# A change to a kernel

A Trainium2 kernel in Tile for eight cores. Each change is traced through the code before it is run; then its result is given, and at the end why.

## The inputs

From the reference program:

~~~python
kernel_name = 'mk_recurrent_d1_jaxref_r4_265dea'
~~~

The reference program's inputs, by name, type and shape, before any split over the cores:

~~~text
L0_attn_x: bfloat16 [8, 512, 256]
L0_attn_W_qkv: bfloat16 [256, 768]
L0_attn_b_qkv: bfloat16 [768]
L0_attn_W_proj: bfloat16 [256, 256]
L0_attn_b_proj: bfloat16 [256]
L0_ffn_gate_w: bfloat16 [7, 256]
L0_ffn_expert_bias: bfloat16 [7]
L0_ffn_sw1: bfloat16 [256, 256]
L0_ffn_sb1: bfloat16 [256]
L0_ffn_sw2: bfloat16 [256, 256]
L0_ffn_sb2: bfloat16 [256]
L0_ffn_rw1: bfloat16 [7, 256, 256]
L0_ffn_rb1: bfloat16 [7, 256]
L0_ffn_rw2: bfloat16 [7, 256, 256]
L0_ffn_rb2: bfloat16 [7, 256]
~~~

## The kernel

This version passes the check below.

~~~python
import concourse.bass as bass
import concourse.tile as tile
from concourse import mybir
from concourse.libnrt import (
    PhysicalAddress,
    get_dma_mask_from_physical,
    logical_to_physical_core_id,
)
from concourse.masks import make_identity
F32 = mybir.dt.float32
BF16 = mybir.dt.bfloat16
AF = mybir.ActivationFunctionType
ALU = mybir.AluOpType
AX = mybir.AxisListType
PSUM = bass.MemoryType.PSUM
DRAM = bass.MemoryType.DRAM
DIAGS = [0, 1, 2, 4, 8, 16, 32, 64, 128, 256]
ND = 10
NEG = -1.0e30
POOL_PRODUCTS = [(0, 0), (0, 1), (1, 9), (1, 0), (1, 1)]
def input_shard_spec():
    return {"L0_attn_x": (("core_a", "core_b", "hbm"), None, None)}
def kernel(tc: tile.TileContext, ins: dict, outs: list) -> None:
    nc = tc.nc
    V, A, P, T, S = nc.vector, nc.scalar, nc.gpsimd, nc.tensor, nc.sync
    x_d = ins["L0_attn_x"]
    wqkv_d, bqkv_d = ins["L0_attn_W_qkv"], ins["L0_attn_b_qkv"]
    wp_d, bp_d = ins["L0_attn_W_proj"], ins["L0_attn_b_proj"]
    gate_d, eb_d = ins["L0_ffn_gate_w"], ins["L0_ffn_expert_bias"]
    sw1_d, sb1_d = ins["L0_ffn_sw1"], ins["L0_ffn_sb1"]
    sw2_d, sb2_d = ins["L0_ffn_sw2"], ins["L0_ffn_sb2"]
    rw1_d, rb1_d = ins["L0_ffn_rw1"], ins["L0_ffn_rb1"]
    rw2_d, rb2_d = ins["L0_ffn_rw2"], ins["L0_ffn_rb2"]
    out_d = outs[0]
    with (
        tc.tile_pool(name="const", bufs=1) as cp,
        tc.tile_pool(name="work", bufs=1) as wp,
        tc.tile_pool(name="rot", bufs=2) as rp,
        tc.tile_pool(name="dram", bufs=1, space=DRAM) as dp,
        tc.tile_pool(name="psg", bufs=3, space=PSUM) as pg,
        tc.tile_pool(name="psh", bufs=3, space=PSUM) as ph,
        tc.tile_pool(name="pso", bufs=2, space=PSUM) as po,
        tc.manual_schedule(
            engines={
                mybir.EngineType.Activation,
                mybir.EngineType.DVE,
                mybir.EngineType.Pool,
                mybir.EngineType.SP,
                mybir.EngineType.PE,
            }
        ),
    ):
        x = wp.tile([128, 4, 256], BF16, name="x")
        xv = x_d[0].rearrange("(b p) c -> p b c", p=128)
        grow = cp.tile([14, 128], BF16, name="grow")
        rows = cp.tile([20, 128], BF16, name="rows")
        wqkv = cp.tile([128, 2, 768], BF16, name="wqkv")
        wqkv_v = wqkv_d.rearrange("(k p) n -> p k n", p=128)
        w1 = cp.tile([128, 16, 256], BF16, name="w1")
        w2 = cp.tile([128, 16, 256], BF16, name="w2")
        wpr = cp.tile([128, 2, 256], BF16, name="wpr")
        bvb = cp.tile([128, 2], BF16, name="bvb")
        rw1v = rw1_d.rearrange("e (k p) h -> p (e k) h", p=128)
        rw2v = rw2_d.rearrange("e (k p) h -> p (e k) h", p=128)
        S.dma_start(out=x[:, 0:2], in_=xv[:, 0:2])
        S.dma_start(out=x[:, 2:4], in_=xv[:, 2:4])
        S.dma_start(out=grow[:], in_=gate_d.rearrange("e (k p) -> (e k) p", p=128))
        S.dma_start(out=wqkv[:, 0], in_=wqkv_v[:, 0])
        S.dma_start(out=wqkv[:, 1], in_=wqkv_v[:, 1])
        S.dma_start(out=rows[0:4], in_=bqkv_d[0:512].rearrange("(r p) -> r p", p=128))
        S.dma_start(out=w1[:, 14:16], in_=sw1_d.rearrange("(k p) h -> p k h", p=128))
        S.dma_start(out=w1[:, 0:6], in_=rw1v[:, 0:6])
        with nc.allow_non_contiguous_dma("256 bias elements"):
            for a in range(2):
                S.dma_start(
                    out=bvb[:, a : a + 1],
                    in_=bqkv_d[512:768].rearrange("(h a d o) -> a d h o", a=2, d=8, o=1)[a],
                )
        for a in range(2):
            S.dma_start(
                out=wpr[:, a], in_=wp_d.rearrange("(h a d) c -> a d h c", a=2, d=8)[a]
            )
        S.dma_start(out=w1[:, 6:14], in_=rw1v[:, 6:14])
        S.dma_start(out=w2[:, 14:16], in_=sw2_d.rearrange("(k p) h -> p k h", p=128))
        S.dma_start(out=w2[:, 0:14], in_=rw2v[:, 0:14])
        b2 = cp.tile([128, 256], BF16, name="b2")
        bp = cp.tile([128, 256], BF16, name="bp")
        ident = cp.tile([128, 128], BF16, name="ident")
        V.memset(ident[:], 0.0)
        P.affine_select(
            out=ident[:],
            in_=ident[:],
            pattern=[[-1, 128]],
            compare_op=ALU.not_equal,
            fill=1.0,
            base=0,
            channel_multiplier=1,
        )
        ident = ident[:]
        ebias = cp.tile([128, 7], BF16, name="ebias")
        P.dma_start(out=ebias[:], in_=eb_d[:].partition_broadcast(128))
        P.dma_start(out=rows[4:18], in_=rb1_d.rearrange("e (k p) -> (e k) p", p=128))
        P.dma_start(out=rows[18:20], in_=sb1_d[:].rearrange("(k p) -> k p", p=128))
        warm = cp.tile([128, 512], BF16, name="warm")
        V.memset(warm[:], 0.0)
        eps = cp.tile([128, 1], F32, name="eps")
        V.memset(eps[:], 1e-5)
        dummy = cp.tile([128, 1], F32, name="dummy")
        A.activation(out=dummy[:], in_=eps[:], func=AF.Sqrt)
        ones = cp.tile([128, 128], BF16, name="ones")
        V.memset(ones[:], 1.0)
        kT = wp.tile([128, 2, 768], BF16, name="kT")
        V.memset(kT[:, :, 0:256], 0.0)
        vs = wp.tile([128, 8, 4, 256], BF16, name="vs")
        V.memset(vs[0:64, 5:8, 0, :], 0.0)
        v_dr = dp.tile([520, 256], BF16, name="v_dr")
        S.dma_start(out=v_dr[0:8], in_=warm[0:8, 0:256])
        V.memset(b2[:], 0.0)
        V.memset(bp[:], 0.0)
        S.dma_start(out=b2[0:7], in_=rb2_d[:, :])
        S.dma_start(out=b2[7:8], in_=sb2_d[:].rearrange("(o c) -> o c", o=1))
        S.dma_start(out=bp[0:1], in_=bp_d[:].rearrange("(o c) -> o c", o=1))
        L = wp.tile([128, 4, 8], F32, name="L")
        comb = wp.tile([128, 4, 8], BF16, name="comb")
        V.memset(L[:], NEG)
        combT = wp.tile([128, 512], BF16, name="combT")
        V.memset(combT[:], 0.0)
        V.memset(comb[:], 1.0)
        warm_ps = ph.tile([128, 512], F32, name="warm_ps", tag="h")
        for _ in range(5):
            T.matmul(warm_ps[:], lhsT=warm[:, 0:128], rhs=warm[:], start=True, stop=True)
        hsel = cp.tile([128, 8], BF16, name="hsel")
        P.memset(hsel[:], 1.0)
        P.affine_select(
            out=hsel[:], in_=hsel[:], pattern=[[-16, 8]], compare_op=ALU.is_ge,
            fill=0.0, base=0, channel_multiplier=1,
        )
        P.affine_select(
            out=hsel[:], in_=hsel[:], pattern=[[16, 8]], compare_op=ALU.is_ge,
            fill=0.0, base=15, channel_multiplier=-1,
        )
        maskn = cp.tile([128, 2, ND, 16], BF16, name="maskn")
        P.memset(maskn[:], 0.0)
        for i, d in enumerate(DIAGS):
            if d == 0:
                continue
            if d >= 128:
                P.memset(maskn[:, 0 : (2 if d == 256 else 1), i], NEG)
            else:
                P.affine_select(
                    out=maskn[:, 0, i],
                    in_=maskn[:, 0, i],
                    pattern=[[0, 16]],
                    compare_op=ALU.is_ge,
                    fill=NEG,
                    base=-d,
                    channel_multiplier=1,
                )
        stats = wp.tile([128, 4, 6], F32, name="stats")
        mv = wp.tile([128, 4, 2], F32, name="mv")
        rstd = wp.tile([128, 4], F32, name="rstd")
        xn = wp.tile([128, 4, 256], BF16, name="xn")
        xT = wp.tile([128, 2, 512], BF16, name="xT")
        xnT = wp.tile([128, 2, 512], BF16, name="xnT")
        cols = cp.tile([128, 20], F32, name="cols")
        gT = cp.tile([128, 7, 2], BF16, name="gT")
        bv = cp.tile([128, 2], F32, name="bv")
        xT_ps = po.tile([128, 2, 512], BF16, name="xT_ps", tag="f")
        for b in range(4):
            for k in range(2):
                T.transpose(
                    xT_ps[:, k, b * 128 : (b + 1) * 128], x[:, b, k * 128 : (k + 1) * 128], ident
                )
        g_ps = po.tile([128, 14], BF16, name="g_ps", tag="f")
        T.transpose(g_ps[:], grow[:], ident[0:14, 0:14])
        T.matmul(warm_ps[:], lhsT=warm[:, 0:128], rhs=warm[:], start=True, stop=True)
        rsd = [slice(0, 2), slice(2, 4)]
        def root(g):
            A.activation(out=rstd[:, rsd[g]], in_=mv[:, rsd[g], 1], func=AF.Sqrt, bias=eps[:])
        def normalize(g):
            V.reciprocal(out=rstd[:, rsd[g]], in_=rstd[:, rsd[g]])
            for b in (2 * g, 2 * g + 1):
                V.tensor_scalar(
                    out=xn[:, b],
                    in0=x[:, b],
                    scalar1=mv[:, b, 0:1],
                    scalar2=rstd[:, b : b + 1],
                    op0=ALU.subtract,
                    op1=ALU.mult,
                )
        def transpose_xn(g):
            xnT_ps = pg.tile([128, 2, 256], BF16, name="xnT_ps", tag="g")
            for b in range(2):
                for k in range(2):
                    T.transpose(
                        xnT_ps[:, k, b * 128 : (b + 1) * 128],
                        xn[:, g * 2 + b, k * 128 : (k + 1) * 128],
                        ident,
                    )
            V.tensor_copy(out=xnT[:, :, g * 256 : (g + 1) * 256], in_=xnT_ps[:])
        V.bn_stats(out=stats[:, 0], in_=x[:, 0])
        V.bn_stats(out=stats[:, 1], in_=x[:, 1])
        V.bn_aggr(out=mv[:, 0], in_=stats[:, 0])
        V.bn_aggr(out=mv[:, 1], in_=stats[:, 1])
        root(0)
        V.bn_stats(out=stats[:, 2], in_=x[:, 2])
        normalize(0)
        V.bn_stats(out=stats[:, 3], in_=x[:, 3])
        V.bn_aggr(out=mv[:, 2], in_=stats[:, 2])
        V.bn_aggr(out=mv[:, 3], in_=stats[:, 3])
        A.copy(out=xT[:, 0], in_=xT_ps[:, 0])
        A.copy(out=gT[:].rearrange("p e k -> p (e k)"), in_=g_ps[:])
        A.copy(out=xT[:, 1], in_=xT_ps[:, 1])
        root(1)
        transpose_xn(0)
        normalize(1)
        lg_ps = po.tile([128, 5, 7], F32, name="lg_ps", tag="f")
        for b in range(4):
            for k in range(2):
                T.matmul(
                    lg_ps[:, b],
                    lhsT=xT[:, k, b * 128 : (b + 1) * 128],
                    rhs=gT[:, :, k],
                    start=k == 0,
                    stop=k == 1,
                )
        for k in range(2):
            T.matmul(lg_ps[:, 4], lhsT=ones[:], rhs=gT[:, :, k], start=k == 0, stop=k == 1)
        lg = wp.tile([128, 5, 7], F32, name="lg")
        r1 = wp.tile([128, 4, 7], F32, name="r1")
        r2 = wp.tile([128, 4, 7], F32, name="r2")
        m8 = wp.tile([128, 4, 8], F32, name="m8")
        th = wp.tile([128, 4], F32, name="th")
        wt = wp.tile([128, 4], F32, name="wt")
        bc47 = lambda ap: ap.unsqueeze(2).to_broadcast([128, 4, 7])
        A.copy(out=lg[:], in_=lg_ps[:])
        A.activation(out=dummy[:], in_=eps[:], func=AF.Gelu)
        P.tensor_tensor(
            out=r1[:],
            in0=lg[:, 4].unsqueeze(1).to_broadcast([128, 4, 7]),
            in1=bc47(mv[:, :, 0]),
            op=ALU.mult,
        )
        P.tensor_tensor(out=r1[:], in0=lg[:, 0:4], in1=r1[:], op=ALU.subtract)
        P.tensor_tensor(out=r1[:], in0=r1[:], in1=bc47(rstd[:]), op=ALU.mult)
        P.tensor_tensor(
            out=L[:, :, 0:7],
            in0=r1[:],
            in1=ebias[:].unsqueeze(1).to_broadcast([128, 4, 7]),
            op=ALU.add,
        )
        qT = wp.tile([128, 2, 512], BF16, name="qT")
        cols_ps = po.tile([128, 20], BF16, name="cols_ps", tag="f")
        T.transpose(cols_ps[:], rows[:], ident[0:20, 0:20])
        def project_v(h):
            ps = ph.tile([128, 2, 256], F32, name="v_ps", tag="h")
            for j in range(2):
                b = h * 2 + j
                for k in range(2):
                    T.matmul(
                        ps[:, j],
                        lhsT=xnT[:, k, b * 128 : (b + 1) * 128],
                        rhs=wqkv[:, k, 512:768],
                        start=k == 0,
                        stop=k == 1,
                    )
            return ps
        def keep_v(h, ps):
            A.copy(
                out=vs[:, 0, h * 2 : h * 2 + 2].rearrange("p j (d h) -> p j d h", h=16),
                in_=ps[:].rearrange("p j (h d) -> p j d h", d=16),
            )
        def project_qk(which, h):
            ps = pg.tile([128, 2, 256], F32, name="qk_ps", tag="g")
            for a in range(2):
                for k in range(2):
                    c0 = which * 256 + a * 128
                    T.matmul(
                        ps[:, a],
                        lhsT=wqkv[:, k, c0 : c0 + 128],
                        rhs=xnT[:, k, h * 256 : (h + 1) * 256],
                        start=k == 0,
                        stop=k == 1,
                    )
            for a in range(2):
                bcol = cols[:, which * 2 + a : 1 + which * 2 + a]
                if which == 0:
                    A.activation(
                        out=qT[:, a, h * 256 : (h + 1) * 256],
                        in_=ps[:, a],
                        func=AF.Identity,
                        bias=bcol,
                    )
                else:
                    V.tensor_scalar(
                        out=kT[:, a, (h + 1) * 256 : (h + 2) * 256],
                        in0=ps[:, a],
                        scalar1=bcol,
                        scalar2=None,
                        op0=ALU.add,
                    )
        v0 = project_v(0)
        V.tensor_copy(out=cols[:], in_=cols_ps[:])
        transpose_xn(1)
        for b in range(4):
            V.max(out=m8[:, b], in_=L[:, b])
        V.tensor_tensor(out=th[:], in0=m8[:, :, 0], in1=m8[:, :, 1], op=ALU.subtract)
        project_qk(0, 0)
        project_qk(1, 0)
        A.activation(out=th[:], in_=th[:], func=AF.Tanh, scale=0.5)
        keep_v(0, v0)
        project_qk(0, 1)
        project_qk(1, 1)
        keep_v(1, project_v(1))
        V.tensor_tensor(out=r1[:], in0=L[:, :, 0:7], in1=bc47(m8[:, :, 0]), op=ALU.is_ge)
        V.tensor_tensor(out=r2[:], in0=L[:, :, 0:7], in1=bc47(m8[:, :, 1]), op=ALU.is_ge)
        V.tensor_scalar(
            out=wt[:], in0=th[:], scalar1=-0.5, scalar2=0.5, op0=ALU.mult, op1=ALU.add
        )
        V.tensor_tensor(out=r1[:], in0=r1[:], in1=bc47(th[:]), op=ALU.mult)
        V.tensor_tensor(out=r2[:], in0=r2[:], in1=bc47(wt[:]), op=ALU.mult)
        V.tensor_copy(out=bv[:], in_=bvb[:])
        V.tensor_tensor(out=comb[:, :, 0:7], in0=r1[:], in1=r2[:], op=ALU.add)
        def shift_v(i):
            d = DIAGS[i]
            if d < 16:
                S.dma_start(
                    out=vs[:, i],
                    in_=v_dr[8 - d : 520 - d].rearrange("(b p) c -> p b c", p=128),
                )
            else:
                S.dma_start(out=vs[d:128, i], in_=vs[0 : 128 - d, 0])
                S.dma_start(out=vs[0:d, i, 1:4], in_=vs[128 - d : 128, 0, 0:3])
        sc = []
        for g in range(2):
            sc_g = pg.tile([128, 2, ND, 16], F32, name="sc", tag="g")
            sc.append(sc_g)
        T.matmul(
            sc[0][:].rearrange("p b d h -> p (b d h)"),
            lhsT=ident,
            rhs=maskn[:].rearrange("p b d h -> p (b d h)"),
            start=True,
            stop=False,
            skip_group_check=True,
        )
        prods = {}
        def product(g, i):
            d = DIAGS[i]
            lo = max(g * 256, d // 128 * 128)
            hi = (g + 1) * 256
            on_pool = (g, i) in POOL_PRODUCTS
            pr = rp.tile([128, 2, 256], BF16, name="pr", tag="prp" if on_pool else "pr", bufs=6)
            (P if on_pool else V).tensor_tensor(
                out=pr[:, :, 0 : hi - lo],
                in0=qT[:, :, lo:hi],
                in1=kT[:, :, 256 + lo - d : 256 + hi - d],
                op=ALU.mult,
            )
            prods[g, i] = pr, lo, hi
        def score(g, i):
            if (g, i) not in prods:
                product(g, i)
            pr, lo, hi = prods[g, i]
            for b in range(lo // 128, hi // 128):
                for a in range(2):
                    T.matmul(
                        sc[g][:, b - g * 2, i, a * 8 : (a + 1) * 8],
                        lhsT=pr[:, a, b * 128 - lo : (b + 1) * 128 - lo],
                        rhs=hsel[:],
                        start=g > 0,
                        stop=True,
                        skip_group_check=True,
                    )
        hT = wp.tile([128, 8, 2, 512], BF16, name="hT")
        bc = wp.tile([128, 7, 512], BF16, name="bc")
        def first_layer(e, j):
            bcol = 18 if e == 7 else 4 + 2 * e
            ps = ph.tile([128, 512], F32, name="h_ps", tag="h")
            for k in range(2):
                T.matmul(
                    ps[:],
                    lhsT=w1[:, 2 * e + k, j * 128 : (j + 1) * 128],
                    rhs=xnT[:, k],
                    start=k == 0,
                    stop=k == 1,
                )
            A.activation(
                out=hT[:, e, j], in_=ps[:], func=AF.Gelu, bias=cols[:, bcol + j : bcol + j + 1]
            )
        def gate(e, engine):
            engine.tensor_tensor(
                out=hT[:, e],
                in0=hT[:, e],
                in1=bc[:, e].unsqueeze(1).to_broadcast([128, 2, 512]),
                op=ALU.mult,
            )
        sxs = []
        def before_exp(g):
            mx = rp.tile([128, 2, 16], F32, name="mx", tag="mx")
            V.tensor_reduce(
                out=mx[:], in_=sc[g][:].rearrange("p b d h -> p b h d"), axis=AX.X, op=ALU.max
            )
            sx = rp.tile([128, 2, ND, 16], F32, name="sx", tag="sx")
            V.tensor_tensor(
                out=sx[:],
                in0=sc[g][:],
                in1=mx[:].unsqueeze(2).to_broadcast([128, 2, ND, 16]),
                op=ALU.subtract,
            )
            sxs.append(sx)
        for i in POOL_PRODUCTS:
            product(*i)
        cT_ps = po.tile([8, 512], BF16, name="cT_ps", tag="f")
        comb_dr = dp.tile([7, 512], BF16, name="comb_dr")
        S.dma_start(out=v_dr[8:520].rearrange("(b p) c -> p b c", p=128), in_=vs[:, 0])
        shift_v(7)
        shift_v(6)
        def load_bc(lo, hi):
            S.dma_start(
                out=bc[:, lo:hi].rearrange("p e t -> p (e t)"),
                in_=comb_dr[lo:hi].rearrange("e t -> (e t)").partition_broadcast(128),
            )
        first_layer(7, 0)
        for b in range(4):
            T.transpose(cT_ps[:, b * 128 : (b + 1) * 128], comb[:, b], ident)
        A.copy(out=combT[0:8], in_=cT_ps[:])
        S.dma_start(out=comb_dr[:], in_=combT[0:7])
        shift_v(5)
        shift_v(1)
        shift_v(2)
        load_bc(0, 2)
        shift_v(3)
        load_bc(2, 4)
        shift_v(4)
        load_bc(4, 7)
        for i in (2, 3, 4, 5, 6, 7, 8):
            product(0, i)
        for i in (2, 3):
            product(1, i)
        score(0, 2)
        score(0, 3)
        score(0, 0)
        first_layer(7, 1)
        score(0, 4)
        score(0, 5)
        score(0, 6)
        first_layer(0, 0)
        score(0, 7)
        score(0, 8)
        score(0, 1)
        before_exp(0)
        first_layer(0, 1)
        for i in (4, 5, 6, 7, 8):
            product(1, i)
        score(1, 2)
        score(1, 3)
        first_layer(1, 0)
        score(1, 9)
        score(1, 4)
        first_layer(1, 1)
        score(1, 5)
        score(1, 6)
        first_layer(2, 0)
        score(1, 7)
        score(1, 8)
        score(1, 0)
        score(1, 1)
        before_exp(1)
        first_layer(2, 1)
        gate(1, P)
        gate(2, P)
        gate(0, V)
        wn = wp.tile([128, 4, ND, 16], BF16, name="wn")
        for g in range(2):
            A.activation(out=sxs[g][:], in_=sxs[g][:], func=AF.Exp, scale=0.25)
        for g in range(2):
            sx = sxs[g]
            sm = rp.tile([128, 2, 16], F32, name="sm", tag="sm")
            V.tensor_reduce(
                out=sm[:], in_=sx[:].rearrange("p b d h -> p b h d"), axis=AX.X, op=ALU.add
            )
            V.reciprocal(out=sm[:], in_=sm[:])
            V.tensor_tensor(
                out=wn[:, g * 2 : g * 2 + 2],
                in0=sx[:],
                in1=sm[:].unsqueeze(2).to_broadcast([128, 2, ND, 16]),
                op=ALU.mult,
            )
        avT = wp.tile([128, 2, 512], BF16, name="avT")
        s_all = []
        tsls = [slice(b * 128, (b + 1) * 128) for b in range(4)]
        def weighted_values(b):
            prod = rp.tile([128, ND, 256], BF16, name="prod", tag="prod", bufs=4)
            wb = lambda i0, i1: (
                wn[:, b, i0:i1].unsqueeze(2).to_broadcast([128, i1 - i0, 16, 16])
            )
            v4 = lambda ap: ap.rearrange("p i (d h) -> p i d h", h=16)
            for i0, i1 in ((0, 4), (4, 8)):
                V.tensor_tensor(
                    out=v4(prod[:, i0:i1]), in0=v4(vs[:, i0:i1, b]), in1=wb(i0, i1), op=ALU.mult
                )
            V.tensor_tensor(out=prod[:, 0:4], in0=prod[:, 0:4], in1=prod[:, 4:8], op=ALU.add)
            terms = [0, 1, 2, 3]
            for i, back in ((8, 1), (9, 2)):
                if b >= back:
                    terms.append(i)
                    V.tensor_tensor(
                        out=v4(prod[:, i : i + 1]),
                        in0=v4(vs[:, 0:1, b - back]),
                        in1=wb(i, i + 1),
                        op=ALU.mult,
                    )
            prods[b] = prod, terms
        def sum_values(b):
            prod, terms = prods[b]
            ps = pg.tile([128, 2, 128], F32, name="av_ps", tag="g")
            for a in range(2):
                for i in terms:
                    T.matmul(
                        ps[:, a],
                        lhsT=prod[:, i, a * 128 : (a + 1) * 128],
                        rhs=ident,
                        start=i == 0,
                        stop=i == terms[-1],
                    )
            for a in range(2):
                A.activation(
                    out=avT[:, a, tsls[b]], in_=ps[:, a], func=AF.Identity, bias=bv[:, a : a + 1]
                )
        def project_out(b):
            s_ps = (pg if b == 3 else ph).tile(
                [128, 256], F32, name="s_ps", tag="g" if b == 3 else "h"
            )
            for a in range(2):
                T.matmul(
                    s_ps[:], lhsT=avT[:, a, tsls[b]], rhs=wpr[:, a], start=a == 0, stop=False
                )
            T.matmul(s_ps[:], lhsT=ones[:], rhs=bp[:], start=False, stop=True)
            s_all.append(s_ps)
        o = wp.tile([128, 4, 256], BF16, name="o")
        every = wp.tile([128, 4, 8, 256], BF16, name="every")
        f_all = []
        def open_second(h):
            f_ps = po.tile([128, 2, 256], F32, name="f_ps", tag="f")
            f_all.append(f_ps)
            for j in range(2):
                T.matmul(
                    f_ps[:, j],
                    lhsT=combT[:, tsls[h + 2 * j]],
                    rhs=b2[:],
                    start=j == 0,
                    stop=False,
                    skip_group_check=True,
                )
        def second_layer(experts, blocks):
            for e in experts:
                for b in blocks:
                    for j in range(2):
                        T.matmul(
                            f_all[b % 2][:, b // 2],
                            lhsT=hT[:, e, j, tsls[b]],
                            rhs=w2[:, 2 * e + j],
                            start=False,
                            stop=e == 6 and j == 1,
                            skip_group_check=True,
                        )
        def finish_block(b):
            gl = rp.tile([128, 256], F32, name="gl", tag="gl")
            A.activation(out=gl[:], in_=f_all[b % 2][:, b // 2], func=AF.Silu)
            V.tensor_tensor(out=gl[:], in0=s_all[b][:], in1=gl[:], op=ALU.mult)
            V.tensor_tensor(out=o[:, b], in0=gl[:], in1=x[:, b], op=ALU.add)
        every_block = range(4)
        open_second(0)
        open_second(1)
        second_layer((7,), every_block)
        first_layer(3, 0)
        first_layer(3, 1)
        first_layer(4, 0)
        second_layer((0,), every_block)
        first_layer(4, 1)
        second_layer((1,), (0, 1))
        first_layer(5, 0)
        second_layer((1,), (2, 3))
        first_layer(5, 1)
        weighted_values(0)
        gate(3, P)
        gate(4, P)
        sum_values(0)
        first_layer(6, 0)
        second_layer((2,), every_block)
        first_layer(6, 1)
        A.activation(out=dummy[:], in_=eps[:], func=AF.Silu)
        project_out(0)
        weighted_values(1)
        sum_values(1)
        gate(5, V)
        gate(6, V)
        second_layer((3,), every_block)
        project_out(1)
        weighted_values(2)
        weighted_values(3)
        second_layer((4, 5, 6), (0,))
        finish_block(0)
        second_layer((4, 5, 6), (1,))
        finish_block(1)
        sum_values(2)
        second_layer((4, 5, 6), (2,))
        project_out(2)
        finish_block(2)
        sum_values(3)
        second_layer((4, 5, 6), (3,))
        project_out(3)
        finish_block(3)
        out_v = out_d.rearrange("r (b p) c -> b p r c", p=128)
        with tc.collective(
            replica_groups=[list(range(8))], shared_outs=[every[:]], sems=4
        ) as cc:
            for arm in tc.SwitchCoreId([mybir.EngineType.Pool, mybir.EngineType.SP], n=128):
                rank = arm.logical % 8
                lead = logical_to_physical_core_id(
                    arm.logical - rank, arm.node_id_4, trn_type="TRN2"
                )
                pa = PhysicalAddress.from_phys(lead)
                if rank == 0:
                    cc.wait_entry_barrier(synchronizes=[every[:]])
                for b in range(4):
                    if rank:
                        cc.remote_dma(
                            every[:, b, rank],
                            o[:, b],
                            remote_sem=cc.sems[b],
                            pid=pa.pnc,
                            routing_id=pa.rid,
                            dma_engine_mask=get_dma_mask_from_physical(arm.pa.phys, lead),
                        )
                    else:
                        total = 0
                        for r in range(1, 8):
                            src = logical_to_physical_core_id(
                                arm.logical + r, arm.node_id_4, trn_type="TRN2"
                            )
                            total += get_dma_mask_from_physical(src, lead).bit_count()
                        S.dma_start(out=out_v[b, :, 0], in_=o[:, b])
                        cc.wait_inc(cc.sems[b], total, acquire=[every[:, b]])
                        S.dma_start(out=out_v[b, :, 1:8], in_=every[:, b, 1:8])
~~~

## The check

Each version is built for the chip and then run in the instruction-level simulator with its race detector on. The run must end, and the outputs must be finite and agree with the reference within bounds. A version can fail by a data race, a semaphore race, a deadlock, NaN or inf, wrong values, a read of memory that it has not written, or a refusal by the build. The simulator fills memory that was never written with NaN and refuses most reads of bytes that still belong to an earlier tile. Tile gives a tile its slot at its first write; tiles of one tag take their slots in the order in which the code first writes them, while other ready work may be reordered; a deadlock over slots is found when the kernel is built.

## Change 1, to the kernel above

~~~diff
--- before.py
+++ after.py
@@ -67,9 +67,15 @@
         S.dma_start(out=grow[:], in_=gate_d.rearrange("e (k p) -> (e k) p", p=128))
         S.dma_start(out=wqkv[:, 0], in_=wqkv_v[:, 0])
         S.dma_start(out=wqkv[:, 1], in_=wqkv_v[:, 1])
+        v_dr = dp.tile([520, 256], BF16, name="v_dr")
+        warm = cp.tile([128, 512], BF16, name="warm")
+        V.memset(warm[:], 0.0)
+        S.dma_start(out=v_dr[0:8], in_=warm[0:8, 0:256])
         S.dma_start(out=rows[0:4], in_=bqkv_d[0:512].rearrange("(r p) -> r p", p=128))
         S.dma_start(out=w1[:, 14:16], in_=sw1_d.rearrange("(k p) h -> p k h", p=128))
         S.dma_start(out=w1[:, 0:6], in_=rw1v[:, 0:6])
+        S.dma_start(out=w1[:, 6:14], in_=rw1v[:, 6:14])
+        S.dma_start(out=w2[:, 14:16], in_=sw2_d.rearrange("(k p) h -> p k h", p=128))
         with nc.allow_non_contiguous_dma("256 bias elements"):
             for a in range(2):
                 S.dma_start(
@@ -80,8 +86,6 @@
             S.dma_start(
                 out=wpr[:, a], in_=wp_d.rearrange("(h a d) c -> a d h c", a=2, d=8)[a]
             )
-        S.dma_start(out=w1[:, 6:14], in_=rw1v[:, 6:14])
-        S.dma_start(out=w2[:, 14:16], in_=sw2_d.rearrange("(k p) h -> p k h", p=128))
         S.dma_start(out=w2[:, 0:14], in_=rw2v[:, 0:14])
         b2 = cp.tile([128, 256], BF16, name="b2")
         bp = cp.tile([128, 256], BF16, name="bp")
@@ -101,8 +105,6 @@
         P.dma_start(out=ebias[:], in_=eb_d[:].partition_broadcast(128))
         P.dma_start(out=rows[4:18], in_=rb1_d.rearrange("e (k p) -> (e k) p", p=128))
         P.dma_start(out=rows[18:20], in_=sb1_d[:].rearrange("(k p) -> k p", p=128))
-        warm = cp.tile([128, 512], BF16, name="warm")
-        V.memset(warm[:], 0.0)
         eps = cp.tile([128, 1], F32, name="eps")
         V.memset(eps[:], 1e-5)
         dummy = cp.tile([128, 1], F32, name="dummy")
@@ -113,13 +115,8 @@
         V.memset(kT[:, :, 0:256], 0.0)
         vs = wp.tile([128, 8, 4, 256], BF16, name="vs")
         V.memset(vs[0:64, 5:8, 0, :], 0.0)
-        v_dr = dp.tile([520, 256], BF16, name="v_dr")
-        S.dma_start(out=v_dr[0:8], in_=warm[0:8, 0:256])
         V.memset(b2[:], 0.0)
         V.memset(bp[:], 0.0)
-        S.dma_start(out=b2[0:7], in_=rb2_d[:, :])
-        S.dma_start(out=b2[7:8], in_=sb2_d[:].rearrange("(o c) -> o c", o=1))
-        S.dma_start(out=bp[0:1], in_=bp_d[:].rearrange("(o c) -> o c", o=1))
         L = wp.tile([128, 4, 8], F32, name="L")
         comb = wp.tile([128, 4, 8], BF16, name="comb")
         V.memset(L[:], NEG)
@@ -249,6 +246,9 @@
             in1=ebias[:].unsqueeze(1).to_broadcast([128, 4, 7]),
             op=ALU.add,
         )
+        P.dma_start(out=b2[0:7], in_=rb2_d[:, :])
+        P.dma_start(out=b2[7:8], in_=sb2_d[:].rearrange("(o c) -> o c", o=1))
+        P.dma_start(out=bp[0:1], in_=bp_d[:].rearrange("(o c) -> o c", o=1))
         qT = wp.tile([128, 2, 512], BF16, name="qT")
         cols_ps = po.tile([128, 20], BF16, name="cols_ps", tag="f")
         T.transpose(cols_ps[:], rows[:], ident[0:20, 0:20])
@@ -421,6 +421,7 @@
                 in_=comb_dr[lo:hi].rearrange("e t -> (e t)").partition_broadcast(128),
             )
         first_layer(7, 0)
+        first_layer(7, 1)
         for b in range(4):
             T.transpose(cT_ps[:, b * 128 : (b + 1) * 128], comb[:, b], ident)
         A.copy(out=combT[0:8], in_=cT_ps[:])
@@ -440,7 +441,6 @@
         score(0, 2)
         score(0, 3)
         score(0, 0)
-        first_layer(7, 1)
         score(0, 4)
         score(0, 5)
         score(0, 6)
@@ -460,11 +460,11 @@
         first_layer(1, 1)
         score(1, 5)
         score(1, 6)
+        score(1, 0)
+        score(1, 1)
         first_layer(2, 0)
         score(1, 7)
         score(1, 8)
-        score(1, 0)
-        score(1, 1)
         before_exp(1)
         first_layer(2, 1)
         gate(1, P)
@@ -577,35 +577,37 @@
         first_layer(3, 1)
         first_layer(4, 0)
         second_layer((0,), every_block)
-        first_layer(4, 1)
-        second_layer((1,), (0, 1))
-        first_layer(5, 0)
-        second_layer((1,), (2, 3))
-        first_layer(5, 1)
         weighted_values(0)
         gate(3, P)
+        first_layer(4, 1)
         gate(4, P)
+        second_layer((1,), (0,))
+        first_layer(5, 0)
+        second_layer((1,), (1,))
+        first_layer(5, 1)
+        second_layer((1,), (2,))
+        gate(5, P)
+        first_layer(6, 0)
+        second_layer((1,), (3,))
         sum_values(0)
-        first_layer(6, 0)
-        second_layer((2,), every_block)
         first_layer(6, 1)
         A.activation(out=dummy[:], in_=eps[:], func=AF.Silu)
+        second_layer((2,), every_block)
         project_out(0)
         weighted_values(1)
+        gate(6, V)
         sum_values(1)
-        gate(5, V)
-        gate(6, V)
         second_layer((3,), every_block)
         project_out(1)
         weighted_values(2)
-        weighted_values(3)
         second_layer((4, 5, 6), (0,))
         finish_block(0)
+        sum_values(2)
         second_layer((4, 5, 6), (1,))
+        project_out(2)
+        weighted_values(3)
         finish_block(1)
-        sum_values(2)
         second_layer((4, 5, 6), (2,))
-        project_out(2)
         finish_block(2)
         sum_values(3)
         second_layer((4, 5, 6), (3,))
~~~

### Trace

1. Hunks in order.
 - Load block: `v_dr`, `warm`, its memset and the `v_dr[0:8]` write move up into the SP load list. `w1[:, 6:14]` and `w2[:, 14:16]` move ahead of the `bvb`/`wpr` loads.
 - The old copies of these lines go.
 - The three `b2`/`bp` row loads move from SP to Pool, after the `L` arithmetic.
 - `first_layer(7, 1)` moves ahead of the `cT_ps` transposes (tag "h", `hT[:, 7, 1]`).
 - `score(1, 0)` and `score(1, 1)` move ahead of `first_layer(2, 0)` (bank `sc[1]`).
 - Tail: `weighted_values`, gates, first layers, `second_layer((1,), ...)`, `sum_values`, `project_out(2)` are reordered; `gate(5)` goes from V to P (tags "h", "g", "prod", "gl", banks `f_all`).

2. Names. `dp`, `cp` and `V` exist before the load block. `warm` is created and cleared by `V.memset(warm[:], 0.0)` before `S.dma_start(out=v_dr[0:8], in_=warm[0:8, 0:256])`. Later uses (`warm_ps` matmuls) come after. Removing the lower definitions leaves no second tile and no missing name. Every pool tile keeps its shape, so space is unchanged.

3. Could SP stall for ever on `warm`? The SP queue waits for the memset, which is now the first instruction on V and has no input, so it finishes. The `x` loads were issued before. The zero rows of `v_dr` precede the reads `v_dr[8 - d : 520 - d]`, which for d = 8 start at row 0 and for d = 1 at row 7. Tile derives the DRAM dependency from the tile accesses, so the wait on completion is emitted, which matters since the Trainium skill's DMA page says queue order alone does not order two DMAs.

4. `w1`/`w2` order: slices 0:6, 6:14, 14:16 of `w1` and 14:16, 0:14 of `w2` are still each loaded once and are disjoint.

5. `b2`/`bp` on Pool. `V.memset(b2[:], 0.0)` and `V.memset(bp[:], 0.0)` stay earlier in the code, so the row DMAs are write-after-write dependents. Readers: `rhs=b2[:]` in `open_second`, `rhs=bp[:]` in `project_out`, both far later. Could a Pool stall close a cycle? The Pool instructions before them wait for `lg` (A), `mv`, `rstd` and `ebias`, none of which needs `b2`. The Pool products behind them wait only for `qT` and `kT`. No cycle appears. A plain DMA from Pool is legal, into SBUF, and the row shapes 7x256, 1x256, 1x256 match.

6. `first_layer(7, 1)` before the transposes. Tag "h", 3 slots, order: `warm_ps`, `v_ps`, `v_ps`, h(7,0), h(7,1). h(7,0) takes the `warm_ps` slot, free after the PE matmuls; h(7,1) takes the first `v_ps` slot, freed by `keep_v(0, v0)` on A, issued earlier. h(0,0) then takes the second `v_ps` slot. A runs Gelu(7,0), Gelu(7,1), then the `combT` copy; nothing in the two Gelus needs `combT`. `cols` is complete from `V.tensor_copy(out=cols[:], in_=cols_ps[:])`.

7. Does this disturb the "pr" rotation, where V waits for PE work written later? Six slots; V products are (0,2)..(0,8) as numbers 0 to 6, (1,2) as 7, (1,3) as 8. Number 6 waits for `score(0, 2)`, 7 for `score(0, 3)`, 8 for `score(0, 4)`. Ahead of those on PE are h(7,0), h(7,1), the `comb` transposes and `score(0, 0)`, whose product is on Pool. `comb` is written by V before any product. So PE reaches `score(0, 4)` without needing products 6 to 8. Numbers 9 to 13, (1,4)..(1,8), reuse slots of 3 to 7; 13 waits for `score(1, 2)`, whose product is number 7. All close.

8. `score(1, 0)` and `score(1, 1)` earlier. Their products come from `POOL_PRODUCTS`, five tiles in six "prp" slots, so Pool never waits for PE. In `sc[1]` each matmul has `start=g > 0`, a clear of the bank's bits; does an altered order lose data? The Trainium skill's PSUM page says `first_mm` clears bits and not data, and every column set here gets one matmul, so order has no effect. The columns of all live diagonals are written before `before_exp(1)`: i = 2, 3, 9, 4, 5, 6, 0, 1, 7, 8, ten in all. i = 9 with g = 1 has lo = 256, hi = 512, both blocks.

9. Tail, first layers and gates. h(4,0), h(4,1), then `gate(4, P)`; h(5,0), h(5,1), then `gate(5, P)`; h(6,0), h(6,1), then `gate(6, V)`. Each gate follows both halves it reads and precedes the `second_layer` of its expert. `gate(5, P)` has only SBUF operands in the same form as `gate(3, P)`, and its `bc` rows come from `load_bc(4, 7)`. Gates 0, 1 and 2 were written earlier.

10. Tail, coverage of the sums. Expert 1: blocks 0, 1, 2, 3 one call each. Experts 7, 0, 2, 3 take `every_block`; 4, 5, 6 go block by block. Each pair appears once, all with `start=False` behind `open_second`'s `start=j == 0`, so no partial sum is cleared.

11. Tag "h" end: ..., h(5,1), h(6,0), h(6,1), s0, s1, s2. s0 takes the slot of h(5,1), s1 that of h(6,0), s2 that of h(6,1); all freed by Gelus written before. No h tile is allocated after s0, so keeping s0 to s2 until `finish_block` blocks nobody. `s_all` still appends in the order 0, 1, 2, 3.

12. Tag "g": `sc[0]`, `sc[1]`, av0, av1, av2, av3, s3. The two `sc` slots are freed by `before_exp`, the av slots by the A activations inside `sum_values`. s3 reuses av1's slot or an earlier-freed one.

13. Producers before consumers: `weighted_values` 0, 1, 2, 3 each precede the same `sum_values`; `sum_values(2)` precedes `project_out(2)`, which precedes `finish_block(2)`. "prod" has four slots for four tiles. "gl" alternates two slots, released by V in order.

14. Cross-engine cycle at the end? V runs weighted(1), gate 6, weighted(2), finish(0), weighted(3), finish(1). Finish(0) needs PE block 0 and A's Silu, which need gate 6 and no weighted(3). A runs Silu(0), avT 2, Silu(1); avT 2 needs weighted(2), before finish(0) on V. PE runs block 0, sum 2, block 1, project 2, block 2. No back edge.

15. PSUM banks: `f_all[0]` holds blocks 0 and 2 in one 2 KiB bank. Silu(0) reads it while block 2's matmuls wait to write; Tile serializes same-bank pairs of two engines, and Silu(0) is written first. `f_all[1]` likewise for 1 and 3.

16. The collective part is untouched; `o[:, b]` is still written once per block before it is sent.

17. Weighing: nothing fails on the printed lines. The riskiest new access is the Pool load of `b2`/`bp`, closed by the earlier `V.memset` and by Tile's tracking up to `open_second` and `project_out`; next is the moved `first_layer(7, 1)`, closed by `keep_v(0, v0)`. The forecast is a pass, with leftover risk in slot order that the build would reveal.

Verdict before the run: it passes the check (chance of passing: 90 in 100).

### Result

The version passed the check.

## Why change 1 passed

A near version read memory that it had not written, or went out of bounds:

~~~text
concourse.bass_interp.WorkerFailure: Worker process crashed during simulation: 1 (exit code 1), 2 (exit code 1), 3 (exit code 1), 4 (exit code 1), 5 (exit code 1), 6 (exit code 1), 7 (exit code 1), 8 (exit code 1)
Worker 1 raised RuntimeError: Attempt to read data for sbuf tensor hT_345 (id: 45) accessed memory that's partially uninitialized
(The other workers' errors are in this exception's `raised`, and on stderr.)
~~~

From that version to this one:

~~~diff
--- before.py
+++ after.py
@@ -580,6 +580,6 @@
         weighted_values(0)
         gate(3, P)
+        first_layer(4, 1)
         gate(4, P)
-        first_layer(4, 1)
         second_layer((1,), (0,))
         first_layer(5, 0)
~~~

The fragile place is the rewritten tail, where gates now sit between first layers. `gate(4, P)` calls `engine.tensor_tensor` in place on `hT[:, e]`, so it reads both halves of expert 4. `first_layer(4, 0)` writes only `hT[:, 4, 0]`; the other half comes from `first_layer(4, 1)`, through the `A.activation` with `out=hT[:, e, j]`.

In this version `first_layer(4, 1)` stands directly above `gate(4, P)`, so the read depends on that write and waits for it.

The near version differs only in having the two lines swapped. Its gate then read `hT[:, 4]` with one half unwritten. The message says `hT_345` was "partially uninitialized", which fits one written half. It does not name the instruction, but the gate is the reader: of the two swapped lines only the gate reads `hT`, and every other read of expert 4 stands below both of its first layers.

The deciding rule is Tile's: it derives dependencies from accesses in the order traced, so a read written ahead of its producer gets no wait for it. The message confirms that the order matters. The starting kernel had both first layers of expert 4 well before `gate(4, P)`.

The other moved gates keep the rule: `gate(5, P)` follows `first_layer(5, 1)` and `gate(6, V)` follows `first_layer(6, 1)`.

On a chip. No chip run of this version is shown, and a pass in the simulator leaves that open.

The trace in hindsight. The forecast was right. Step 9 decided it: "h(4,0), h(4,1), then `gate(4, P)`" is exactly the order that the near version broke, and the step checked both halves for experts 5 and 6 too. Recounted: tag "pr" number 13 takes the slot of number 7, s0 takes the slot of h(5,1), s3 takes that of av1, and `sc[1]` gets ten diagonals. Step 17 named the `b2`/`bp` load as the riskiest access rather than the gates. The pass settles its doubt over slot order at the build, and the doubts over the Pool row loads and the earlier `first_layer(7, 1)` in the simulator.

To carry over. When an in-place operation over a whole tile slice is moved among the calls that fill that slice piece by piece, check that every piece it reads, here both `j` halves of `hT[:, e]`, is written above it in the code.
